# Per-expert loops of ScalarE, GpSimd, VectorE and TensorE moved onto one shared peeled schedule, with the closing layer-norm loop on VectorE peeled as well

A Trainium2 kernel in raw Bass, reviewed for correctness before it was run.

## The reference

~~~python
import numpy as np
import jax
import jax.numpy as jnp
def _softmax(x, axis=-1):
    return jax.nn.softmax(x, axis=axis)
def _gelu(x):
    return jax.nn.gelu(x, approximate=True)
def _silu(x):
    return jax.nn.silu(x)
def _sigmoid(x):
    return jax.nn.sigmoid(x)
def _layernorm(x, axis=-1, eps=1e-05):
    m = jnp.mean(x, axis=axis, keepdims=True)
    v = jnp.var(x, axis=axis, keepdims=True)
    return (x - m) / jnp.sqrt(v + eps)
def _scatter_add(tgt, idx, src, axis=0):
    return tgt.at[idx].add(src)
def _segment_sum(src, seg, n):
    return jax.ops.segment_sum(src, seg, n)
kernel_name = 'mk_sandwich_d1_jaxref_r4_62c996'
def setup_inputs(seed: int=0):
    np.random.seed(seed)
    _w = jnp.asarray
    def _L0_attn_setup():
        import jax, jax.numpy as jnp
        import numpy as np
        B, N, D_MODEL, HEADS, DFF, M = (4, 1024, 256, 16, 1024, 64)
        DH = D_MODEL // HEADS
        EPS_K = 0.0001
        LN_EPS = 1e-05
        def softmax_kernel(x, proj, is_query):
            norm = x.shape[-1] ** (-0.25)
            ratio = proj.shape[0] ** (-0.5)
            xp = jnp.einsum('bhnd,md->bhnm', x * norm, proj)
            diag = jnp.sum(jnp.square(x), axis=-1, keepdims=True) * 0.5 * (norm * norm)
            if is_query:
                stab = jnp.max(xp, axis=-1, keepdims=True)
            else:
                stab = jnp.max(xp, axis=(-1, -2), keepdims=True)
            return ratio * (jnp.exp(xp - diag - stab) + EPS_K)
        def layer_norm(x, g, b):
            mu = jnp.mean(x, axis=-1, keepdims=True)
            var = jnp.mean(jnp.square(x - mu), axis=-1, keepdims=True)
            return (x - mu) * jax.lax.rsqrt(var + LN_EPS) * g + b
        key = jax.random.key(seed)
        ks = jax.random.split(key, 12)
        s = 0.02
        return {'video': jax.random.normal(ks[0], (B, N, D_MODEL), jnp.float32), 'Wq': jax.random.normal(ks[1], (D_MODEL, D_MODEL), jnp.float32) * s, 'bq': jnp.zeros((D_MODEL,), jnp.float32), 'Wk': jax.random.normal(ks[2], (D_MODEL, D_MODEL), jnp.float32) * s, 'bk': jnp.zeros((D_MODEL,), jnp.float32), 'Wv': jax.random.normal(ks[3], (D_MODEL, D_MODEL), jnp.float32) * s, 'bv': jnp.zeros((D_MODEL,), jnp.float32), 'Wo': jax.random.normal(ks[4], (D_MODEL, D_MODEL), jnp.float32) * s, 'bo': jnp.zeros((D_MODEL,), jnp.float32), 'proj': jax.random.normal(ks[5], (M, DH), jnp.float32), 'W1': jax.random.normal(ks[6], (DFF, D_MODEL), jnp.float32) * s, 'b1': jnp.zeros((DFF,), jnp.float32), 'W2': jax.random.normal(ks[7], (D_MODEL, DFF), jnp.float32) * s, 'b2': jnp.zeros((D_MODEL,), jnp.float32), 'g2': jnp.ones((D_MODEL,), jnp.float32), 'be2': jnp.zeros((D_MODEL,), jnp.float32), 'g3': jnp.ones((D_MODEL,), jnp.float32), 'be3': jnp.zeros((D_MODEL,), jnp.float32)}
    _L0_attn_in = _L0_attn_setup()
    def _L0_ffn_setup():
        import jax, jax.numpy as jnp
        import numpy as np
        B, S, D = (4, 1024, 256)
        DD = 4 * D
        N_EXPERTS = 8
        CAPACITY = 1.0
        LN_EPS = 1e-05
        key = jax.random.key(seed)
        ks = jax.random.split(key, 8)
        s1 = 1.0 / np.sqrt(D)
        s2 = 1.0 / np.sqrt(DD)
        return {'x': jax.random.normal(ks[0], (B, S, D), jnp.float32), 'gate_w': jax.random.normal(ks[1], (N_EXPERTS, D), jnp.float32) * 0.02, 'ln_w': jnp.ones((D,), jnp.float32), 'ln_b': jnp.zeros((D,), jnp.float32), 'fc1s': jax.random.normal(ks[2], (N_EXPERTS, DD, D), jnp.float32) * s1, 'b1s': jax.random.normal(ks[3], (N_EXPERTS, DD), jnp.float32) * s1, 'fc2s': jax.random.normal(ks[4], (N_EXPERTS, D, DD), jnp.float32) * s2, 'b2s': jax.random.normal(ks[5], (N_EXPERTS, D), jnp.float32) * s2}
    _L0_ffn_in = _L0_ffn_setup()
    _d = {'L0_attn_video': _L0_attn_in['video'], 'L0_attn_Wq': _L0_attn_in['Wq'], 'L0_attn_bq': _L0_attn_in['bq'], 'L0_attn_Wk': _L0_attn_in['Wk'], 'L0_attn_bk': _L0_attn_in['bk'], 'L0_attn_Wv': _L0_attn_in['Wv'], 'L0_attn_bv': _L0_attn_in['bv'], 'L0_attn_Wo': _L0_attn_in['Wo'], 'L0_attn_bo': _L0_attn_in['bo'], 'L0_attn_proj': _L0_attn_in['proj'], 'L0_attn_W1': _L0_attn_in['W1'], 'L0_attn_b1': _L0_attn_in['b1'], 'L0_attn_W2': _L0_attn_in['W2'], 'L0_attn_b2': _L0_attn_in['b2'], 'L0_attn_g2': _L0_attn_in['g2'], 'L0_attn_be2': _L0_attn_in['be2'], 'L0_attn_g3': _L0_attn_in['g3'], 'L0_attn_be3': _L0_attn_in['be3'], 'L0_ffn_gate_w': _L0_ffn_in['gate_w'], 'L0_ffn_ln_w': _L0_ffn_in['ln_w'], 'L0_ffn_ln_b': _L0_ffn_in['ln_b'], 'L0_ffn_fc1s': _L0_ffn_in['fc1s'], 'L0_ffn_b1s': _L0_ffn_in['b1s'], 'L0_ffn_fc2s': _L0_ffn_in['fc2s'], 'L0_ffn_b2s': _L0_ffn_in['b2s']}
    _x0 = _d['L0_attn_video']
    _d['L0_attn_video'] = jax.random.normal(jax.random.fold_in(jax.random.key(seed), 1), (8, 512, 256), dtype=_x0.dtype)
    del _x0
    return _d
def reference(L0_attn_video, L0_attn_Wq, L0_attn_bq, L0_attn_Wk, L0_attn_bk, L0_attn_Wv, L0_attn_bv, L0_attn_Wo, L0_attn_bo, L0_attn_proj, L0_attn_W1, L0_attn_b1, L0_attn_W2, L0_attn_b2, L0_attn_g2, L0_attn_be2, L0_attn_g3, L0_attn_be3, L0_ffn_gate_w, L0_ffn_ln_w, L0_ffn_ln_b, L0_ffn_fc1s, L0_ffn_b1s, L0_ffn_fc2s, L0_ffn_b2s):
    def _L0_attn_ref(video, Wq, bq, Wk, bk, Wv, bv, Wo, bo, proj, W1, b1, W2, b2, g2, be2, g3, be3):
        import jax, jax.numpy as jnp
        import numpy as np
        B, N, D_MODEL, HEADS, DFF, M = (4, 1024, 256, 16, 1024, 64)
        DH = D_MODEL // HEADS
        EPS_K = 0.0001
        LN_EPS = 1e-05
        def softmax_kernel(x, proj, is_query):
            norm = x.shape[-1] ** (-0.25)
            ratio = proj.shape[0] ** (-0.5)
            xp = jnp.einsum('bhnd,md->bhnm', x * norm, proj)
            diag = jnp.sum(jnp.square(x), axis=-1, keepdims=True) * 0.5 * (norm * norm)
            if is_query:
                stab = jnp.max(xp, axis=-1, keepdims=True)
            else:
                stab = jnp.max(xp, axis=(-1, -2), keepdims=True)
            return ratio * (jnp.exp(xp - diag - stab) + EPS_K)
        def layer_norm(x, g, b):
            mu = jnp.mean(x, axis=-1, keepdims=True)
            var = jnp.mean(jnp.square(x - mu), axis=-1, keepdims=True)
            return (x - mu) * jax.lax.rsqrt(var + LN_EPS) * g + b
        b, n, d = video.shape
        split = lambda t: t.reshape(b, n, HEADS, DH).transpose(0, 2, 1, 3)
        q = split(video @ Wq.T + bq)
        k = split(video @ Wk.T + bk)
        v = split(video @ Wv.T + bv)
        qp = softmax_kernel(q, proj, is_query=True)
        kp = softmax_kernel(k, proj, is_query=False)
        k_sum = jnp.sum(kp, axis=2)
        denom = jnp.einsum('bhnm,bhm->bhn', qp, k_sum)
        ctx = jnp.einsum('bhnm,bhnd->bhmd', kp, v)
        out = jnp.einsum('bhnm,bhmd->bhnd', qp, ctx) / denom[..., None]
        attn = out.transpose(0, 2, 1, 3).reshape(b, n, d) @ Wo.T + bo
        x = layer_norm(video + attn, g2, be2)
        ff = jax.nn.relu(x @ W1.T + b1) @ W2.T + b2
        return layer_norm(x + ff, g3, be3)
    def _L0_ffn_ref(x, gate_w, ln_w, ln_b, fc1s, b1s, fc2s, b2s):
        import jax, jax.numpy as jnp
        import numpy as np
        B, S, D = (4, 1024, 256)
        DD = 4 * D
        N_EXPERTS = 8
        CAPACITY = 1.0
        LN_EPS = 1e-05
        og_shape = x.shape
        d = og_shape[-1]
        xf = x.reshape(-1, d)
        bs = xf.shape[0]
        n = gate_w.shape[0]
        k = int(bs * CAPACITY) // n
        scores = jax.nn.softmax(xf @ gate_w.T, axis=-1)
        vals, idx = jax.lax.top_k(scores.T, k)
        kept_w = vals.T
        kept_idx = idx.T
        flat_idx = kept_idx.reshape(-1)
        y = xf[flat_idx].reshape(k, n, d)
        mu = y.mean(-1, keepdims=True)
        var = ((y - mu) ** 2).mean(-1, keepdims=True)
        y = (y - mu) * jax.lax.rsqrt(var + LN_EPS) * ln_w + ln_b
        h = jnp.einsum('knd,nfd->knf', y, fc1s) + b1s
        h = jax.nn.gelu(h, approximate=True)
        out = jnp.einsum('knf,ndf->knd', h, fc2s) + b2s
        out = out * kept_w[..., None]
        xf = xf.at[flat_idx].add(out.reshape(k * n, d))
        return xf.reshape(og_shape)
    x = L0_attn_video
    x = x + _layernorm(_L0_attn_ref(_layernorm(x, axis=-1), L0_attn_Wq, L0_attn_bq, L0_attn_Wk, L0_attn_bk, L0_attn_Wv, L0_attn_bv, L0_attn_Wo, L0_attn_bo, L0_attn_proj, L0_attn_W1, L0_attn_b1, L0_attn_W2, L0_attn_b2, L0_attn_g2, L0_attn_be2, L0_attn_g3, L0_attn_be3), axis=-1)
    x = x + _layernorm(_L0_ffn_ref(_layernorm(x, axis=-1), L0_ffn_gate_w, L0_ffn_ln_w, L0_ffn_ln_b, L0_ffn_fc1s, L0_ffn_b1s, L0_ffn_fc2s, L0_ffn_b2s), axis=-1)
    return x
_drawn_inputs = setup_inputs
def setup_inputs(seed=0):
    import zlib
    import numpy as np
    out = dict(_drawn_inputs(seed))
    spreads = {'L0_attn_bq': (0.0, 2.0),
     'L0_attn_bk': (0.0, 2.0),
     'L0_attn_bv': (0.0, 0.525),
     'L0_attn_bo': (0.0, 0.1),
     'L0_attn_b1': (0.0, 0.361),
     'L0_attn_b2': (0.0, 0.1),
     'L0_attn_g2': (1.0, 0.2),
     'L0_attn_be2': (0.0, 0.1),
     'L0_attn_g3': (1.0, 0.2),
     'L0_attn_be3': (0.0, 0.1),
     'L0_ffn_ln_w': (1.0, 0.6),
     'L0_ffn_ln_b': (0.0, 0.8)}
    factors = {'L0_attn_Wq': 64.0,
     'L0_attn_Wk': 64.0,
     'L0_attn_Wv': 8.0,
     'L0_attn_Wo': 3.702,
     'L0_attn_proj': 64.0,
     'L0_ffn_b1s': 8.0,
     'L0_ffn_b2s': 26.312}
    for name, (base, spread) in spreads.items():
        noise = np.random.default_rng([zlib.crc32(name.encode()), seed]).standard_normal(out[name].shape)
        drawn = base * np.exp(spread * noise) if base else spread * noise
        out[name] = jnp.asarray(drawn.astype(out[name].dtype))
    for name, factor in factors.items():
        out[name] = (out[name] * factor).astype(out[name].dtype)
    return out
~~~

## The kernel before

This version passed the check below.

Parts that the change does not touch are left out, as marked.

~~~python
from contextlib import ExitStack
import numpy as np
import concourse.bass as bass
from concourse import mybir
ALU = mybir.AluOpType
ACT = mybir.ActivationFunctionType
F32 = mybir.dt.float32
BF16 = mybir.dt.bfloat16
I32 = mybir.dt.int32
U32 = mybir.dt.uint32
AX_X = mybir.AxisListType.X
RMAX = bass.bass_isa.ReduceOp.max
P = 128
B, N, D = 8, 512, 256
T = B * N
TT = N // P
C = D // P
H, DH, M = 16, 16, 64
G = 2
HG = H // G
PAIRS = H // 2
FF = 1024
FC = FF // P
EPS_K = 1e-4
N_CONST = 12
N_SEL = 15
LN_EPS = 1e-5
LNS = 6
NORM = DH ** -0.25
E = 8
KEEP = T // E
SEG = P // E
SEGW = T // SEG
ROW = D + E
GT = KEEP // P
ROUNDS, CANDS = 10, 7
SA, SB = 32, 16
SR = P // SA
M_JOBS, M_SLOTS = 12, 4
J_MX, J_MH, J_MY = 0, 2, 10
A_JOBS, X_JOBS, F_JOBS = 26, 12, 16
(J_XT, J_K, J_Q, J_V, J_DK, J_DQ, J_CTX, J_KSUM, J_CTXT, J_OUT, J_OT, J_AT, J_WO) = (
    0, 2, 4, 6, 8, 10, 12, 13, 14, 15, 18, 22, 24)
J_XK, J_XQ, J_TQ = 0, 4, 8
J_X2T, J_H, J_Y, J_XFT, J_G = 0, 2, 10, 12, 14
def wait(eng, sem, value):
    if isinstance(value, int) and value <= 0:
        return
    eng.wait_ge(sem, value)
class Steps:
    def __init__(self, eng, sem, per, i):
        self.eng, self.sem, self.per, self.i, self.n = eng, sem, per, i, 0
    def put(self, ins):
        ins.then_inc(self.sem, 1)
        self.n += 1
    def sync(self):
        self.eng.wait_ge(self.sem, self.i * self.per + self.n)
    def link(self, ins):
        self.put(ins)
# ... lines 60 to 62 left out
def build(nc, video, WqT, bq, WkT, bk, WvT, bv, WoT, bo, projT, W1T, b1, W2T, b2, g2, be2, g3, be3,
          gateT, ln_w, ln_b, fc1T, b1s, fc2T, b2s, out, stop=None):
    with ExitStack() as ctx:
        def sb(name, shape, dt=F32):
            return ctx.enter_context(nc.sbuf_tensor(name, shape, dt))
        def sem(name):
            return ctx.enter_context(nc.semaphore(name))
        pA = [ctx.enter_context(nc.psum_tensor(f"pA{s}", [P, 512], F32)) for s in range(2)]
        pX = [ctx.enter_context(nc.psum_tensor(f"pX{s}", [P, 2, 512], F32)) for s in range(2)]
        pF = [ctx.enter_context(nc.psum_tensor(f"pF{s}", [P, 512], F32)) for s in range(2)]
        pM = [pX[k // 2][:, k % 2, :] for k in range(4)]
        x1_d = nc.dram_tensor("x1_scratch", (T, D), F32, kind="Internal").ap()
        acc_d = nc.dram_tensor("acc_scratch", (T, D), F32, kind="Internal").ap()
        row_d = nc.dram_tensor("row_scratch", (T, ROW), F32, kind="Internal").ap()
# ... lines 77 to 209 left out
        x1_out, xf_out, y_out, sc_out = sem("x1_out"), sem("xf_out"), sem("y_out"), sem("sc_out")
        dve_n, dve_a, dve_f = sem("dve_n"), sem("dve_a"), sem("dve_f")
        sel_const, sel_step, s_turned, s_ready = sem("sel_const"), sem("sel_step"), sem("s_turned"), sem("s_ready")
        cnt_ready, tot_ready, dve_s = sem("cnt_ready"), sem("tot_ready"), sem("dve_s")
        pair_ready, off_ready, place_ready, place_turned = sem("pair_ready"), sem("off_ready"), sem("place_ready"), sem("place_turned")
        onehot_ready, ids_ready, rbd_ready, spread_ready, idx_ready = (
            sem("onehot_ready"), sem("ids_ready"), sem("rbd_ready"), sem("spread_ready"), sem("idx_ready"))
        m_ready, xgT_ready, he_ready, yo_ready = sem("m_ready"), sem("xgT_ready"), sem("he_ready"), sem("yo_ready")
        w1e_in, w2e_in, b1e_in, b2e_in = sem("w1e_in"), sem("w2e_in"), sem("b1e_in"), sem("b2e_in")
        idxg_ready, idxs_ready, b1cur_ready, wnext_ready, wcur_ready = (
            sem("idxg_ready"), sem("idxs_ready"), sem("b1cur_ready"), sem("wnext_ready"), sem("wcur_ready"))
        gathered, scattered, og_ready = sem("gathered"), sem("scattered"), sem("og_ready")
        acc_in = [sem(f"acc_in{k}") for k in range(2)]
        x1_in = [sem(f"x1_in{k}") for k in range(2)]
        out_done = [sem(f"out_done{k}") for k in range(2)]
        stl_ready, vl_ready, vel_ready, rl_ready, nl_ready, ol_ready = (
            sem("stl_ready"), sem("vl_ready"), sem("vel_ready"), sem("rl_ready"), sem("nl_ready"), sem("ol_ready"))
        STEPS_N, STEPS_A, STEPS_F = 1, 13, 16
        SEL_STEPS = 4
        vid_d = video.rearrange("(b t p) d -> b p t d", t=TT, p=P)
        x1_t = x1_d.rearrange("(b t p) d -> b p t d", t=TT, p=P)
        acc_t = acc_d.rearrange("(b t p) d -> b p t d", t=TT, p=P)
        row_t = row_d.rearrange("(b t p) r -> b p t r", t=TT, p=P)
        def batches(eng, body):
            body(0, None)
            body(1, 0)
            with eng.Fori(2, B - 1) as i:
                body(i, i - 1)
            body(B - 1, B - 2)
            body(None, B - 1)
        out_t = out.rearrange("(b t p) d -> b p t d", t=TT, p=P)
        waits_met = sem("waits_met")
        def settled(eng):
            eng.sem_inc(waits_met, 1)
        block = ctx.enter_context(nc.Block())
        @block.sync
        def _(sp):
            def load_x(i):
                wait(sp, xn_ready, i * TT)
                sp.dma_start(xin[:], vid_d[i]).then_inc(xin_in, 16)
            def body(i, f):
                if i is not None and not (isinstance(i, int) and i == B - 1):
                    load_x(i + 1)
                if f is not None:
                    wait(sp, x1_ready, f)
                    sp.dma_start(xres[:], vid_d[f]).then_inc(xres_in, 16)
                    for ready, done, dst, src in ((x1_ready, x1_out, x1_t[f], x1[:]), (xf_ready, xf_out, acc_t[f], xf[:]),
                                                  (y_ready, y_out, row_t[f][:, :, 0:D], y[:]),
                                                  (sc_ready, sc_out, row_t[f][:, :, D:ROW], sct[:])):
                        sp.wait_ge(ready, f + 1)
                        sp.dma_start(dst, src).then_inc(done, 16)
            load_x(0)
            for w, src in ((wk, WkT), (wq, WqT), (wv, WvT)):
                sp.dma_start(w[:], src.rearrange("(c p) n -> p c n", p=P)).then_inc(w_in, 16)
            for w, src in ((wo, WoT), (w1, W1T), (w2, W2T)):
                sp.dma_start(w[:], src.rearrange("(c p) n -> p c n", p=P)).then_inc(wff_in, 16)
            batches(sp, body)
            if stop != "x1":
                sp.dma_start(b1e[:], b1s).then_inc(b1e_in, 16)
                def load_expert(e):
                    wait(sp, m_ready, (e - 1) * M_JOBS + J_MY)
                    sp.dma_start(w1e[:], fc1T[e].rearrange("(c p) n -> p c n", p=P)).then_inc(w1e_in, 16)
                    wait(sp, m_ready, e * M_JOBS)
                    sp.dma_start(w2e[:], fc2T[e].rearrange("(c p) n -> p c n", p=P)).then_inc(w2e_in, 16)
                    wait(sp, yo_ready, e * 2)
                    sp.dma_start(b2cur[:], b2s[e].partition_broadcast(P)).then_inc(b2e_in, 16)
                sp.wait_ge(f_ready, (B - 1) * F_JOBS + J_Y + 2)
                load_expert(0)
                with sp.Fori(1, E) as e:
                    load_expert(e)
                for s in (x1_out, xf_out, y_out, sc_out):
# ... lines 281 to 290 left out
                last(1, 1, 0)
                with sp.Fori(0, B // 2 - 1) as j2:
                    for k in range(2):
                        put(j2 * 2 + k, k)
                        last(j2 * 2 + k + 2, k, 0)
                for k in range(2):
                    put(B - 2 + k, k)
# ... lines 298 to 305 left out
        def _(act):
            act.dma_start(bqk[:, 0, :], bq).then_inc(w_in, 16)
            act.dma_start(bqk[:, 1, :], bk).then_inc(w_in, 16)
            act.dma_start(bv_b[:], bv.partition_broadcast(P)).then_inc(w_in, 16)
            act.dma_start(bo_b[:], bo.partition_broadcast(P)).then_inc(w_in, 16)
            act.wait_ge(const_ready, 2)
            for g in range(HG):
                act.dma_start(projbd[DH * g:DH * g + DH, M * g:M * g + M], projT).then_inc(wproj_in, 16)
            for c in range(C):
                act.dma_start(gate[:, c, 0:E], gateT[c * P:(c + 1) * P, :]).then_inc(wff_in, 16)
            act.dma_start(b1c[:], b1).then_inc(wff_in, 16)
            for dst, src in ((b2_b, b2), (g2_b, g2), (be2_b, be2), (g3_b, g3), (be3_b, be3), (lnw_b, ln_w), (lnb_b, ln_b)):
                act.dma_start(dst[:], src.partition_broadcast(P)).then_inc(wff_in, 16)
            def take_a(i, n, dst, func, done, **kw):
                act.wait_ge(a_ready, i * A_JOBS + n + 1)
                nc.scalar.activation(dst, pA[n % 2][:], func, **kw).then_inc(done, 1)
            def take_f(f, n, dst, func, done, **kw):
                act.wait_ge(f_ready, f * F_JOBS + n + 1)
                nc.scalar.activation(dst, pF[n % 2][:], func, **kw).then_inc(done, 1)
            def xk_copy(i, t):
                act.wait_ge(x_ready, i * X_JOBS + J_XK + t + 1)
                nc.scalar.activation(kp[:, t, :], pX[t % 2][:].rearrange("p a b -> p (a b)"), ACT.Copy).then_inc(xk_ready, 1)
            def squares(i, m):
                wait(act, dg_ready, i * 4 + m - 1)
                take_a(i, J_DK + m, sq[:, m % 2].rearrange("p a b -> p (a b)"), ACT.Square, sq_ready)
            def relu(f, n):
                take_f(f, J_H + n, h[:, n, :], ACT.Relu, h_ready, bias=b1c[:, n:n + 1])
            def exps(i, t):
                act.wait_ge(ks_ready, i * TT + t + 1)
                nc.scalar.activation(kp[:, t, :], kp[:, t, :], ACT.Exp).then_inc(ke_ready, 1)
                act.wait_ge(qs_ready, i * TT + t + 1)
                nc.scalar.activation(qe[:, t, :], qe[:, t, :], ACT.Exp).then_inc(qe_ready, 1)
            def body(i, f):
                if i is not None:
                    for c in range(C):
# ... lines 341 to 365 left out
                if i is not None:
                    for n in range(2):
                        act.wait_ge(a_ready, i * A_JOBS + J_CTX + n + 1)
                        nc.scalar.activation(cs[:, n, :], pA[n][:, 0:G * P], ACT.Copy).then_inc(cs_ready, 1)
                    for n in range(TT):
                        act.wait_ge(x_ready, i * X_JOBS + J_TQ + n + 1)
                        nc.scalar.activation(qp[:, 2 * n, :], pX[n % 2][:, 0, :], ACT.Identity, bias=epsk_c[:, 0:1]).then_inc(qpa_ready, 1)
                    for n in range(3):
                        take_a(i, J_OUT + n, oT[:, n, :], ACT.Copy, oT_ready)
                    for c in range(C):
                        take_a(i, J_AT + c, aT[:, c, :], ACT.Copy, aT_ready)
                if f is not None:
                    for c in range(C):
                        take_f(f, J_XFT + c, x2T[:, c, :], ACT.Copy, xfT_ready)
                    act.wait_ge(ls_ready, f + 1)
                    nc.scalar.activation(lg[:], lg[:], ACT.Exp).then_inc(le_ready, 1)
            act.wait_ge(w_in, 16 * 7)
            act.wait_ge(wff_in, 16 * 13)
            act.wait_ge(const_ready, N_CONST)
            batches(act, body)
            if stop == "x1":
                return
            def take_m(e, n, dst, func, done, **kw):
                act.wait_ge(m_ready, e * M_JOBS + n + 1)
                nc.scalar.activation(dst, pM[n % M_SLOTS], func, **kw).then_inc(done, 1)
            def turned(e):
                for c in range(C):
                    take_m(e, J_MX + c, xgT[:, c, :], ACT.Copy, xgT_ready)
            def expert(e, more):
                act.wait_ge(b1cur_ready, e + 1)
                for n in range(FC):
                    take_m(e, J_MH + n, h[:, n, :], ACT.Gelu_apprx_tanh, he_ready, bias=b1cur[:, n:n + 1])
                if more:
                    turned(e + 1)
            turned(0)
            with act.Fori(0, E - 1) as e:
                expert(e, True)
            expert(E - 1, False)
        @block.gpsimd
        def _(pool):
            nc.gpsimd.memset(projbd[:], 0.0).then_inc(const_ready, 1)
            nc.gpsimd.memset(gate[:], 0.0).then_inc(const_ready, 1)
            nc.gpsimd.memset(ident[:], 0.0).then_inc(const_step, 1)
            pool.wait_ge(const_step, 1)
            nc.gpsimd.affine_select(out=ident[:], in_=ident[:], compare_op=ALU.not_equal, fill=1.0, base=0,
                                    pattern=[[-1, P]], channel_multiplier=1).then_inc(const_ready, 1)
            nc.gpsimd.memset(ones32[:], 1.0).then_inc(const_ready, 1)
            nc.gpsimd.memset(mhalf[:], -0.5).then_inc(const_ready, 1)
            nc.gpsimd.memset(epsk_c[:], EPS_K).then_inc(const_ready, 1)
            nc.gpsimd.memset(headmask[:], 0.0).then_inc(const_step, 1)
            nc.gpsimd.memset(denmask[:], 0.0).then_inc(const_step, 1)
            pool.wait_ge(const_step, 3)
            for k in range(2):
                rows = slice(M * k, M * k + M)
                nc.gpsimd.memset(headmask[rows, DH * k:DH * k + DH], 1.0).then_inc(const_ready, 1)
                for g in range(G):
                    nc.gpsimd.memset(denmask[rows, 4 * g:4 * g + 4, 2 * g + k:2 * g + k + 1], 1.0).then_inc(const_ready, 1)
            def selection_constants():
                nc.gpsimd.memset(ones_row[:], 1.0).then_inc(sel_const, 1)
                nc.gpsimd.memset(zero4[:], 0.0).then_inc(sel_const, 1)
                nc.gpsimd.memset(Rbd[:], 0.0).then_inc(sel_const, 1)
                for k in range(CANDS):
                    nc.gpsimd.memset(step[:, k:k + 1], (k + 1) << 27).then_inc(sel_const, 1)
                nc.gpsimd.memset(thr[:], 0).then_inc(sel_const, 1)
                for m in (blockones, blockbelow, spread, rmask):
                    nc.gpsimd.memset(m[:], 1.0).then_inc(sel_step, 1)
                nc.gpsimd.iota(iota_row[:], [[1, SA]], base=0, channel_multiplier=0).then_inc(sel_step, 1)
                pool.wait_ge(sel_step, 5)
                def keep_where(m, view, pattern, base, mult, n):
# ... lines 435 to 464 left out
            def root(k, i):
# ... lines 466 to 469 left out
                nc.gpsimd.tensor_tensor(rstd[k][:], ve[k][:], mhalf[:], ALU.pow).then_inc(rstd_ready[k], 1)
            def body(i, f):
                if f is not None:
                    root(1, f)
# ... lines 474 to 489 left out
                if f is not None:
                    for k in (2, 3, 4):
                        root(k, f)
                if i is not None and not (isinstance(i, int) and i == B - 1):
                    root(0, i + 1)
                if f is not None:
                    root(5, f)
            pool.wait_ge(w_in, 16 * 7)
            pool.wait_ge(wff_in, 16 * 13)
            root(0, 0)
            selection_constants()
            batches(pool, body)
            if stop == "x1":
                return
            def gather(e):
                pool.wait_ge(idxg_ready, e + 1)
                settled(pool)
                for g in range(GT):
                    pool.indirect_dma_start(xg[:, g, :], None, row_d, bass.IndirectOffsetOnAxis(ap=idx_g[:, g:g + 1], axis=0)
                                            ).then_inc(gathered, 16)
            def scatter(e):
                wait(pool, scattered, e * 16 * GT)
                pool.wait_ge(idxs_ready, e + 1)
                for g in range(GT):
                    pool.wait_ge(og_ready, e * GT + g + 1)
                    settled(pool)
                    pool.indirect_dma_start(acc_d, bass.IndirectOffsetOnAxis(ap=idx_s[:, g:g + 1], axis=0), og[:, g, :], None,
                                            compute_op=ALU.add).then_inc(scattered, 16)
            for s in (xf_out, y_out, sc_out):
                pool.wait_ge(s, 16 * B)
            gather(0)
            with pool.Fori(0, E - 1) as e:
                gather(e + 1)
                scatter(e)
            scatter(E - 1)
            def last(j, k):
                pool.wait_ge(vl_ready, j + 1)
                settled(pool)
                nc.gpsimd.tensor_scalar(vel[:, k], mvl[:, k, :, 1], LN_EPS, None, ALU.add).then_inc(vel_ready, 1)
                pool.wait_ge(vel_ready, j + 1)
                nc.gpsimd.tensor_tensor(rsl[:, k], vel[:, k], mhalf[:], ALU.pow).then_inc(rl_ready, 1)
            with pool.Fori(0, B // 2) as j2:
                for k in range(2):
                    last(j2 * 2 + k, k)
        @block.vector
        def _(dve):
            dve.wait_ge(wproj_in, 16 * HG)
            nc.vector.tensor_scalar(projbd[:], projbd[:], NORM, None, ALU.mult).then_inc(proj_ready, 1)
            dve.wait_ge(w_in, 16 * 7)
            dve.wait_ge(wff_in, 16 * 13)
            dve.wait_ge(const_ready, N_CONST)
            def over_tiles(row):
                return row[:].unsqueeze(1).to_broadcast([P, TT, D])
            def stats(k, steps, src):
                for t in range(TT):
                    ins = nc.vector.bn_stats(st[k][:, t, :], src[:, t, :])
                steps.link(ins)
                settled(dve)
                for t in range(TT):
                    ins = nc.vector.bn_aggr(mv[k][:, t, :], st[k][:, t, :])
                ins.then_inc(var_ready[k], 1)
            def normed(k, i, dst, src):
                dve.wait_ge(rstd_ready[k], i + 1)
                for t in range(TT):
                    ins = nc.vector.tensor_scalar(dst[:, t, :], src[:, t, :], mv[k][:, t, 0:1], rstd[k][:, t:t + 1],
                                                  ALU.subtract, ALU.mult)
# ... lines 556 to 583 left out
            def q_sub(i, t, steps):
# ... lines 585 to 589 left out
                nc.vector.tensor_tensor(qe[:, t, :].rearrange("p (h m) -> p h m", m=M), xq,
                                        qbias[:, t, :].unsqueeze(2).to_broadcast([P, H, M]), ALU.subtract).then_inc(qs_ready, 1)
            def body(i, f):
                if f is not None:
                    sf = Steps(dve, dve_f, STEPS_F, f)
# ... lines 595 to 697 left out
            ln1(0)
            batches(dve, body)
            if stop == "x1":
                return
# ... lines 702 to 705 left out
            def search(rd):
# ... lines 707 to 717 left out
                ss.end()
            with dve.Fori(0, ROUNDS) as rd:
                search(rd)
            t0 = SEL_STEPS * ROUNDS
# ... lines 722 to 748 left out
                    nc.vector.tensor_tensor(oneA[:, c, ss_], dig_a[:, c, :, ss_].rearrange("p e s -> p s e").unsqueeze(3).to_broadcast([P, 4, E, SA]),
                                            iota_row[:].unsqueeze(1).unsqueeze(1).to_broadcast([P, 4, E, SA]), ALU.is_equal)
                    done.link(nc.vector.tensor_tensor(oneB[:, c, ss_, :, 0, :], dig_b[:, c, :, ss_].rearrange("p e s -> p s e").unsqueeze(3).to_broadcast([P, 4, E, SB]),
                                            iota_row[:, 0:SB].unsqueeze(1).unsqueeze(1).to_broadcast([P, 4, E, SB]), ALU.is_equal))
                    nc.vector.tensor_tensor(oneB[:, c, ss_, :, 1, :], oneB[:, c, ss_, :, 0, :],
                                            tilef[:, c, ss_].unsqueeze(2).unsqueeze(3).to_broadcast([P, 4, E, SB]), ALU.mult)
                    done.sync()
                    done.link(nc.vector.tensor_scalar(oneB[:, c, ss_, :, 0, :], oneB[:, c, ss_, :, 0, :], pcol[:, 0:1], None, ALU.mult))
                    nc.vector.tensor_scalar(zero4[:], zero4[:], 0.0, None, ALU.mult).then_inc(onehot_ready, 1)
            dve.wait_ge(ids_ready, 1)
            for k in range(2):
                for q in range(4):
                    ins = nc.vector.tensor_copy(Rbd[SA * q:SA * q + SA, k, q, :],
                                                pX[0][SA * q:SA * q + SA, k, 2 * SB * q:2 * SB * (q + 1)])
            ins.then_inc(rbd_ready, 1)
            dve.wait_ge(spread_ready, 1)
            done.link(nc.vector.tensor_tensor(idm[:], pX[1][:, 0, 0:E * 2 * SB].rearrange("p (x r g) -> p x r g", r=SR, g=GT),
                                              rmask[:].unsqueeze(1).unsqueeze(3).to_broadcast([P, E * 2, SR, GT]), ALU.mult))
            done.link(nc.vector.tensor_reduce(idf[:].rearrange("p e k g -> p (e k) g"), idm[:].rearrange("p x r g -> p x g r"), AX_X, ALU.add))
            nc.vector.scalar_tensor_tensor(out=idx[:], in0=idf[:, :, 1, :], scalar=float(P), in1=idf[:, :, 0, :], op0=ALU.mult,
                                           op1=ALU.add).then_inc(idx_ready, 1)
            dve.wait_ge(idx_ready, 1)
            def idx_for_gather(e):
                wait(dve, gathered, e * 16 * GT)
                nc.vector.tensor_tensor(idx_g[:], idx[:, bass.ds(e, 1), :].rearrange("p a g -> p (a g)"), zero4[:, 0:GT], ALU.add).then_inc(idxg_ready, 1)
            def next_weights(e):
                dve.wait_ge(gathered, (e + 1) * 16 * GT)
                wait(dve, wcur_ready, e)
                nc.vector.tensor_tensor(wnext[:], xg[:, :, bass.ds(e + D, 1)].rearrange("p g a -> p (g a)"), zero4[:, 0:GT], ALU.add).then_inc(wnext_ready, 1)
            def expert(e, more):
                if more:
                    idx_for_gather(e + 1)
                dve.wait_ge(wnext_ready, e + 1)
                wait(dve, og_ready, e * GT)
                nc.vector.tensor_copy(wcur[:], wnext[:]).then_inc(wcur_ready, 1)
                wait(dve, scattered, e * 16 * GT)
                nc.vector.tensor_tensor(idx_s[:], idx[:, bass.ds(e, 1), :].rearrange("p a g -> p (a g)"), zero4[:, 0:GT], ALU.add).then_inc(idxs_ready, 1)
                dve.wait_ge(b2e_in, 16 * (e + 1))
                dve.wait_ge(wcur_ready, e + 1)
                for m in range(2):
                    dve.wait_ge(m_ready, e * M_JOBS + J_MY + m + 1)
                    nc.vector.tensor_tensor(og[:, 2 * m:2 * m + 2, :], pM[(J_MY + m) % M_SLOTS].rearrange("p (a b) -> p a b", a=2),
                                            b2cur[:].unsqueeze(1).to_broadcast([P, 2, D]), ALU.add).then_inc(yo_ready, 1)
                    dve.wait_ge(yo_ready, e * 2 + m + 1)
                    for g in (2 * m, 2 * m + 1):
                        nc.vector.tensor_scalar(og[:, g, :], og[:, g, :], wcur[:, g:g + 1], None, ALU.mult).then_inc(og_ready, 1)
                    if m == 0 and more:
                        next_weights(e + 1)
            def biases(e):
                wait(dve, he_ready, e * FC)
                nc.vector.tensor_tensor(b1cur[:], b1e[:, bass.ds(e, 1), :].rearrange("p a n -> p (a n)"), zero4[:], ALU.add).then_inc(b1cur_ready, 1)
            dve.wait_ge(b1e_in, 16)
            idx_for_gather(0)
            biases(0)
            next_weights(0)
            with dve.Fori(0, E - 1) as e:
                dve.wait_ge(m_ready, e * M_JOBS + J_MX + 2)
                expert(e, True)
                biases(e + 1)
            expert(E - 1, False)
            def last(j, k, j2):
                dve.wait_ge(acc_in[k], 16 * (j2 + 1))
                for t in range(TT):
                    ins = nc.vector.bn_stats(stl[:, k, t, :], acc_s[:, k, t, :])
                ins.then_inc(stl_ready, 1)
                dve.wait_ge(stl_ready, j + 1)
                settled(dve)
                for t in range(TT):
                    ins = nc.vector.bn_aggr(mvl[:, k, t, :], stl[:, k, t, :])
                ins.then_inc(vl_ready, 1)
            def last2(j, k, j2):
                dve.wait_ge(rl_ready, j + 1)
                for t in range(TT):
                    ins = nc.vector.tensor_scalar(acc_s[:, k, t, :], acc_s[:, k, t, :], mvl[:, k, t, 0:1], rsl[:, k, t:t + 1],
                                                  ALU.subtract, ALU.mult)
                ins.then_inc(nl_ready, 1)
                dve.wait_ge(nl_ready, j + 1)
                dve.wait_ge(x1_in[k], 16 * (j2 + 1))
                wait(dve, out_done[k], 16 * j2)
                nc.vector.tensor_tensor(o_s[:, k], acc_s[:, k], x1_s[:, k], ALU.add).then_inc(ol_ready, 1)
            with dve.Fori(0, B // 2) as j2:
                for k in range(2):
                    last(j2 * 2 + k, k, j2)
                for k in range(2):
                    last2(j2 * 2 + k, k, j2)
        @block.tensor
        def _(pe):
            a_taker = ([(xT_ready, 2, c) for c in range(2)] + [(kT_ready, 2, c) for c in range(2)] + [(qT_ready, 2, c) for c in range(2)]
                       + [(v_ready, 2, m) for m in range(2)] + [(sq_ready, 4, m) for m in range(4)] + [(cs_ready, 2, m) for m in range(2)]
                       + [(cx_ready, 2, 1)] + [(oT_ready, 3, m) for m in range(3)] + [(at_ready, 4, t) for t in range(4)]
                       + [(aT_ready, 2, c) for c in range(2)] + [(r_ready, 2, m) for m in range(2)])
            f_taker = ([(x2T_ready, 2, c) for c in range(2)] + [(h_ready, FC, n) for n in range(FC)] + [(z_ready, 2, m) for m in range(2)]
                       + [(xfT_ready, 2, c) for c in range(2)] + [(lg_ready, 2, m) for m in range(2)])
            assert len(a_taker) == A_JOBS and len(f_taker) == F_JOBS
            def slot(takers, jobs, i, n):
                if n < 2:
                    s, per, k = takers[jobs + n - 2]
                    wait(pe, s, (i - 1) * per + k + 1)
                else:
                    s, per, k = takers[n - 2]
                    wait(pe, s, i * per + k + 1)
            def slot_a(i, n):
                slot(a_taker, A_JOBS, i, n)
                return pA[n % 2]
            def slot_f(f, n):
                slot(f_taker, F_JOBS, f, n)
                return pF[n % 2]
            def slot_x(i, n):
                if n < 2:
                    wait(pe, qpa_ready, (i - 1) * TT + TT - 1 + n)
                    wait(pe, qpv_ready, (i - 1) * TT + TT - 1 + n)
                elif n < 6:
                    pe.wait_ge(xk_ready, i * TT + n - 1)
                elif n < 10:
                    pe.wait_ge(qs_ready, i * TT + n - 5)
                else:
                    pe.wait_ge(qpa_ready, i * TT + n - 9)
# ... lines 866 to 885 left out
            def features(i, n, src, t):
                s = slot_x(i, n)
                for g in range(G):
                    ins = nc.tensor.matmul(s[:, g, :], src[:, g, tok(t)], projbd[:], start=True, stop=True)
                ins.then_inc(x_ready, 1)
            def turn_heads(i, m, src):
# ... lines 892 to 899 left out
            def ff_out(f, m):
                pe.wait_ge(h_ready, (f + 1) * FC)
                s = slot_f(f, J_Y + m)
                by_tokens(s, h, w2, m, FC).then_inc(f_ready, 1)
            def body(i, f):
                att, ff = i is not None, f is not None
                if att:
# ... lines 907 to 972 left out
                if att:
# ... lines 974 to 976 left out
                    for g in range(G):
                        s = slot_a(i, J_OUT + g)
                        for q in range(4):
                            ins = nc.tensor.matmul(s[32 * q:32 * q + 32, :], ctxbd[:, 4 * g + q, :], qp[:, 4 * g + q, :],
                                                   start=True, stop=True, tile_position=(0, 32 * q))
                        ins.then_inc(a_ready, 1)
                    s = slot_a(i, J_OUT + 2)
# ... lines 984 to 1015 left out
            pe.wait_ge(wff_in, 16 * 13)
            batches(pe, body)
            if stop == "x1":
                return
# ... lines 1020 to 1024 left out
            ins.then_inc(s_turned, 1)
            with pe.Fori(0, ROUNDS) as rd:
                pe.wait_ge(cnt_ready, (rd + 1) * CANDS)
                nc.tensor.matmul(pA[1][:, 0:CANDS], blockones[:], cnt[:], start=True, stop=True).then_inc(tot_ready, 1)
            pe.wait_ge(pair_ready, 1)
            pe.wait_ge(s_ready, 1)
            nc.tensor.matmul(pA[0][:, 0:2], blockbelow[:], pair_cnt[:], start=True, stop=True)
            nc.tensor.matmul(pA[0][:, 2:3], blockones[:], pair_cnt[:, 0:1], start=True, stop=True).then_inc(off_ready, 1)
            pe.wait_ge(place_ready, 1)
            for c in range(C):
# ... lines 1035 to 1042 left out
                        first, final = n == 1 and s_ == 0, c == C - 1 and s_ == SEG - 1
                        for k in range(2):
                            ins = nc.tensor.matmul(pX[0][:, k, 0:P], oneA[:, c, s_, 4 * k:4 * k + 4, :].rearrange("p e a -> p (e a)"),
                                                   oneB[:, c, s_, 4 * k:4 * k + 4].rearrange("p e k b -> p (e k b)"), start=first, stop=final)
            ins.then_inc(ids_ready, 1)
            pe.wait_ge(rbd_ready, 1)
            for k in range(2):
                ins = nc.tensor.matmul(pX[1][:, 0, tok(k)], spread[:], Rbd[:, k].rearrange("p q b -> p (q b)"), start=True, stop=True)
            ins.then_inc(spread_ready, 1)
            pe.wait_ge(idx_ready, 1)
            m_taker = ([(xgT_ready, 2, c) for c in range(2)] + [(he_ready, FC, n) for n in range(FC)] + [(yo_ready, 2, m) for m in range(2)])
            def slot_m(e, n):
                s, per, k = m_taker[(n - M_SLOTS) % M_JOBS]
                wait(pe, s, (e if n >= M_SLOTS else e - 1) * per + k + 1)
                return pM[n % M_SLOTS]
            def turn_rows(e):
                pe.wait_ge(gathered, (e + 1) * 16 * GT)
                for c in range(C):
                    turn_tokens(slot_m(e, J_MX + c), xg, c).then_inc(m_ready, 1)
            def expert(e, more):
                pe.wait_ge(w1e_in, 16 * (e + 1))
                pe.wait_ge(xgT_ready, (e + 1) * C)
                for n in range(FC):
                    by_features(slot_m(e, J_MH + n), w1e, xgT, n, C).then_inc(m_ready, 1)
                pe.wait_ge(w2e_in, 16 * (e + 1))
                pe.wait_ge(he_ready, (e + 1) * FC)
                for m in range(2):
                    by_tokens(slot_m(e, J_MY + m), h, w2e, m, FC).then_inc(m_ready, 1)
                if more:
                    turn_rows(e + 1)
            turn_rows(0)
            expert(0, True)
            with pe.Fori(1, E - 1) as e:
                expert(e, True)
            expert(E - 1, False)
_COL = lambda a: a.reshape(-1, P).T
_LAYOUT = {
    "video": ("L0_attn_video", lambda a: a.reshape(T, D)),
    "WqT": ("L0_attn_Wq", lambda a: a.T), "bq": ("L0_attn_bq", _COL),
    "WkT": ("L0_attn_Wk", lambda a: a.T), "bk": ("L0_attn_bk", _COL),
    "WvT": ("L0_attn_Wv", lambda a: a.T), "bv": ("L0_attn_bv", None),
    "WoT": ("L0_attn_Wo", lambda a: a.T), "bo": ("L0_attn_bo", None),
    "projT": ("L0_attn_proj", lambda a: a.T),
    "W1T": ("L0_attn_W1", lambda a: a.T), "b1": ("L0_attn_b1", _COL),
    "W2T": ("L0_attn_W2", lambda a: a.T), "b2": ("L0_attn_b2", None),
    "g2": ("L0_attn_g2", None), "be2": ("L0_attn_be2", None),
    "g3": ("L0_attn_g3", None), "be3": ("L0_attn_be3", None),
    "gateT": ("L0_ffn_gate_w", lambda a: a.T),
    "ln_w": ("L0_ffn_ln_w", None), "ln_b": ("L0_ffn_ln_b", None),
    "fc1T": ("L0_ffn_fc1s", lambda a: a.transpose(0, 2, 1)),
    "b1s": ("L0_ffn_b1s", lambda a: a.reshape(E, FC, P).transpose(2, 0, 1)),
    "fc2T": ("L0_ffn_fc2s", lambda a: a.transpose(0, 2, 1)),
    "b2s": ("L0_ffn_b2s", None),
}
def kernel(**inputs):
    import concourse.bacc as bacc
    from concourse.bass_utils import run_bass_kernel_spmd
    nc = bacc.Bacc("TRN2", target_bir_lowering=False, num_devices=1)
    arrays, args = {}, []
    for name, (source, layout) in _LAYOUT.items():
        a = np.asarray(inputs[source])
        a = np.ascontiguousarray(layout(a) if layout else a)
        arrays[name] = a
        args.append(nc.dram_tensor(name, a.shape, mybir.dt.from_np(a.dtype), kind="ExternalInput").ap())
    out = nc.dram_tensor("out", (T, D), F32, kind="ExternalOutput").ap()
    build(nc, *args, out)
# ... lines 1109 to 1111 left out
~~~

## The change

The four engines that work through the eight experts each had their own loop shape. A helper `experts(eng, body)` now gives them one: trip 0 in straight line, trips 1 to `E - 2` in a hardware loop, and the last trip in straight line with `more` false. Work that stood beside the expert body in the VectorE and GpSimd loops moves into it under `if more`. The final VectorE loop over pairs of batches is peeled the same way, so waits whose target is zero in the first trip are not emitted.

~~~diff
--- before.py
+++ after.py
@@ -237,8 +237,13 @@
                 body(i, i - 1)
             body(B - 1, B - 2)
             body(None, B - 1)
         out_t = out.rearrange("(b t p) d -> b p t d", t=TT, p=P)
+        def experts(eng, body):
+            body(0, True)
+            with eng.Fori(1, E - 1) as e:
+                body(e, True)
+            body(E - 1, False)
         waits_met = sem("waits_met")
         def settled(eng):
             eng.sem_inc(waits_met, 1)
         block = ctx.enter_context(nc.Block())
@@ -397,11 +402,9 @@
                     take_m(e, J_MH + n, h[:, n, :], ACT.Gelu_apprx_tanh, he_ready, bias=b1cur[:, n:n + 1])
                 if more:
                     turned(e + 1)
             turned(0)
-            with act.Fori(0, E - 1) as e:
-                expert(e, True)
-            expert(E - 1, False)
+            experts(act, expert)
         @block.gpsimd
         def _(pool):
             nc.gpsimd.memset(projbd[:], 0.0).then_inc(const_ready, 1)
             nc.gpsimd.memset(gate[:], 0.0).then_inc(const_ready, 1)
@@ -517,12 +520,13 @@
                                             compute_op=ALU.add).then_inc(scattered, 16)
             for s in (xf_out, y_out, sc_out):
                 pool.wait_ge(s, 16 * B)
             gather(0)
-            with pool.Fori(0, E - 1) as e:
-                gather(e + 1)
+            def expert(e, more):
+                if more:
+                    gather(e + 1)
                 scatter(e)
-            scatter(E - 1)
+            experts(pool, expert)
             def last(j, k):
                 pool.wait_ge(vl_ready, j + 1)
                 settled(pool)
                 nc.gpsimd.tensor_scalar(vel[:, k], mvl[:, k, :, 1], LN_EPS, None, ALU.add).then_inc(vel_ready, 1)
@@ -776,8 +780,9 @@
                 wait(dve, wcur_ready, e)
                 nc.vector.tensor_tensor(wnext[:], xg[:, :, bass.ds(e + D, 1)].rearrange("p g a -> p (g a)"), zero4[:, 0:GT], ALU.add).then_inc(wnext_ready, 1)
             def expert(e, more):
                 if more:
+                    dve.wait_ge(m_ready, e * M_JOBS + J_MX + 2)
                     idx_for_gather(e + 1)
                 dve.wait_ge(wnext_ready, e + 1)
                 wait(dve, og_ready, e * GT)
                 nc.vector.tensor_copy(wcur[:], wnext[:]).then_inc(wcur_ready, 1)
@@ -793,20 +798,18 @@
                     for g in (2 * m, 2 * m + 1):
                         nc.vector.tensor_scalar(og[:, g, :], og[:, g, :], wcur[:, g:g + 1], None, ALU.mult).then_inc(og_ready, 1)
                     if m == 0 and more:
                         next_weights(e + 1)
+                if more:
+                    biases(e + 1)
             def biases(e):
                 wait(dve, he_ready, e * FC)
                 nc.vector.tensor_tensor(b1cur[:], b1e[:, bass.ds(e, 1), :].rearrange("p a n -> p (a n)"), zero4[:], ALU.add).then_inc(b1cur_ready, 1)
             dve.wait_ge(b1e_in, 16)
             idx_for_gather(0)
             biases(0)
             next_weights(0)
-            with dve.Fori(0, E - 1) as e:
-                dve.wait_ge(m_ready, e * M_JOBS + J_MX + 2)
-                expert(e, True)
-                biases(e + 1)
-            expert(E - 1, False)
+            experts(dve, expert)
             def last(j, k, j2):
                 dve.wait_ge(acc_in[k], 16 * (j2 + 1))
                 for t in range(TT):
                     ins = nc.vector.bn_stats(stl[:, k, t, :], acc_s[:, k, t, :])
@@ -825,13 +828,16 @@
                 dve.wait_ge(nl_ready, j + 1)
                 dve.wait_ge(x1_in[k], 16 * (j2 + 1))
                 wait(dve, out_done[k], 16 * j2)
                 nc.vector.tensor_tensor(o_s[:, k], acc_s[:, k], x1_s[:, k], ALU.add).then_inc(ol_ready, 1)
-            with dve.Fori(0, B // 2) as j2:
+            def two_batches(j2):
                 for k in range(2):
                     last(j2 * 2 + k, k, j2)
                 for k in range(2):
                     last2(j2 * 2 + k, k, j2)
+            two_batches(0)
+            with dve.Fori(1, B // 2) as j2:
+                two_batches(j2)
         @block.tensor
         def _(pe):
             a_taker = ([(xT_ready, 2, c) for c in range(2)] + [(kT_ready, 2, c) for c in range(2)] + [(qT_ready, 2, c) for c in range(2)]
                        + [(v_ready, 2, m) for m in range(2)] + [(sq_ready, 4, m) for m in range(4)] + [(cs_ready, 2, m) for m in range(2)]
@@ -1070,12 +1076,9 @@
                     by_tokens(slot_m(e, J_MY + m), h, w2e, m, FC).then_inc(m_ready, 1)
                 if more:
                     turn_rows(e + 1)
             turn_rows(0)
-            expert(0, True)
-            with pe.Fori(1, E - 1) as e:
-                expert(e, True)
-            expert(E - 1, False)
+            experts(pe, expert)
 _COL = lambda a: a.reshape(-1, P).T
 _LAYOUT = {
     "video": ("L0_attn_video", lambda a: a.reshape(T, D)),
     "WqT": ("L0_attn_Wq", lambda a: a.T), "bq": ("L0_attn_bq", _COL),
~~~

## The check

The check is the build for the chip, then a run in the instruction-level simulator with its race detector on. The run must end, and the outputs must be finite and agree with the reference within bounds. The ways it can end:

A. it passes
B. a data race: two accesses to the same memory (SBUF, PSUM or DRAM) that nothing orders, a PSUM bank conflict among them
C. a semaphore race: a wait that different increments can meet, or an increment or clear that is not ordered with a wait and can change what the wait sees
D. deadlock or hang: instructions wait on each other for ever, whether the build finds the cycle, the simulator stops, or the run times out
E. NaN or inf turns up in an output or on the way
F. wrong values: finite, but they differ from the reference by more than the check allows
G. a read of memory that was never written or still holds another tile's data, or an access out of bounds
H. the build refuses the kernel: no space, an operand or instruction that the hardware rules do not allow, or a check of the builder such as low-precision accumulation
I. the chip stops the program with an error

## The review, before the run

The change should leave each engine's dynamic instruction order as it was, so each stream is compared trip by trip.

**Trip counts (E = 8).** `body(0, True)`, `Fori(1, 7)` and `body(7, False)` give 0, then 1..6, then 7.
- TensorE had exactly this shape before, so it is unchanged.
- ScalarE ran `Fori(0, 7)` and then 7, so the sequence is the same. `turned(0)` stays in front and `turned(e + 1)` covers 1..7.
- GpSimd runs `gather(0)`, then gather 1..7 paired with scatter 0..6, then `scatter(7)`. That makes 8 gathers and 8 scatters, as before.
- VectorE runs `idx_for_gather`, `next_weights` and `biases` for 0 up front and for 1..7 under `more`. Trip 7 has no `m_ready` guard and no `biases`, as before.

**Reuse of `xg`, the place that deserves the least trust.** `gather(e + 1)` overwrites `xg`, which TensorE turns and VectorE reads in `next_weights(e)`.
- The guard `dve.wait_ge(m_ready, e * M_JOBS + J_MX + 2)` moved into `expert`, still ahead of `idx_for_gather(e + 1)`.
- For e = 0 it waits for 2, meaning both transposes are done. VectorE then writes `idx_g` and raises `idxg_ready` to 2, and GpSimd waits for 2 before gathering.
- The `wnext` read precedes the `idx_g` write in VectorE's FIFO, as it did before.
- `idx_g` itself is rewritten only after `gathered` reaches 64·(e + 1).
- Trip 7 issues no gather, so it needs no guard.

**Waits that disappear.** `wait()` drops an integer target of 0 or less. The peeled trips therefore lose five zero targets:
- `scattered >= 0`, once on GpSimd and once on VectorE;
- `og_ready >= 0`;
- `out_done[k] >= 0`, for k = 0 and 1.

In the old loops these were register waits with value 0, already met and ordering nothing. `idx_s`, `wcur` and `o_s` have no earlier user among the operations those waits protect. From e = 1 or j2 = 1 the real targets (64, 4, 16) are still emitted.

**`b1cur`.** `biases(e + 1)` waits for `he_ready >= (e + 1) * FC`, so all eight Gelu reads of expert e are done. It is still the last thing in the trip. ScalarE waits for `b1cur_ready >= e + 1`.

**Cycle check, trip 0.**
- VectorE needs `m_ready` 2 from `turn_rows(0)`, which needs `gathered` 64 from `gather(0)`.
- The products need `he_ready` 8, which ScalarE produces after `biases(0)`.
- `next_weights(1)` needs `gathered` 128. GpSimd issues that gather before `scatter(0)`, after an `idx_g` write earlier in the same VectorE trip.
- `turn_rows(1)` comes after TensorE's second product. No cycle exists.

**`wnext`, `wcur`, `og`.** `next_weights(1)` waits for `wcur_ready` 1 before overwriting `wnext`. The `og` writes of expert e + 1 follow `scattered >= 64·(e + 1)`. Both are unchanged.

**PSUM.** `slot_m` and the `pM[n % M_SLOTS]` rotation are untouched. 12 jobs over 4 slots keeps the phase equal in every trip.

**Closing loop.** `two_batches(0)` plus `Fori(1, 4)` gives j = 0..7, matching GpSimd's `Fori(0, 4)` with two `last` calls per trip. `stl_ready`, `vl_ready`, `rl_ready` and `nl_ready` each get 8 increments against targets 1..8. Both `last` calls precede both `last2` calls, as before.

**Build.**
- `bass.ds` with an integer start was already used by `idx_for_gather(0)`, `next_weights(0)` and `expert(E - 1, False)`.
- `biases` is defined after `expert` but before `experts(dve, expert)` runs, so the closure resolves.
- No new buffer, semaphore or concurrent loop register appears.

**ScalarE tables.** The Trainium skill's "ScalarE: Activation LUTs" says a compiler pass loads the table before each activation that needs it. Straight-line Gelu already existed in the old last trip.

**Numerics.** No operand, dtype or order of arithmetic changes.

Chances: A 0.93, B 0.02, C 0.01, D 0.015, E 0.003, F 0.008, G 0.004, H 0.008, I 0.002.

Forecast: A

## The result

The version passed the check.

## Which parts matter

Each of these was run through the same check:

- the change without its part at lines 780 to 780 (from `idx_for_gather(e + 1)`) of the kernel before: failed with a data race ("RaceCondition: Single-core race (core 0) / WRITE(xg) without proper synchronization with prior op READ(xg) which is PE instruction #2259, but this WRITE is only synchronized with PE instructions through #2258. The current op is SDMA packets on SWDGE queue 0 (qPoolDynamic) engines 0,1,2,3,4,5,6,7,8,9,10,11,12,13,14,15 (#4 on engine 0). / Prior Instruction I-4296 :  PE Matmult wait:S[gathered]>=64 out=[dt.float32@pX0_set:[[1024, 128], [1, 128]]] in=[dt.float32@ident_set:[[128, 128], [1, 128]], dt.float32@xg_set:[[1056, 128], [1, 128]]] start_tensor_calc=Tr")
- the change without its part at lines 797 to 808 (from `def biases(e):`) of the kernel before: passed the check

## Why

**The guard on `xg`.** `gather(e + 1)` on GpSimd overwrites `xg`, and `turn_rows(e)` on TensorE reads it.

The order comes from one line that the change moved into VectorE's `expert`: `dve.wait_ge(m_ready, e * M_JOBS + J_MX + 2)`. It stands directly before `idx_for_gather(e + 1)`. That call raises `idxg_ready`, and `gather` waits for it with `pool.wait_ge(idxg_ready, e + 1)`.

The target is 12·e + 2. At trip 0 it is 2, which is the count after the two `turn_tokens` jobs of `turn_rows(0)`.

**The run without the guard.** With the part at line 780 left out, the wait was gone altogether, because the other VectorE part had removed it from the loop. The check then failed with "WRITE(xg) without proper synchronization with prior op READ(xg)".

The read named there carries `wait:S[gathered]>=64`. `turn_rows(e)` waits for (e + 1)·16·4, so 64 can only be `turn_rows(0)`. The conflicting write comes from the SWDGE queue; in the code it must be a later gather, as `gather(0)` lands before that read. The remaining waits tie the write to TensorE only "through #2258", one instruction before the read.

**No other wait covers it.** `idx_for_gather(e + 1)` also waits for `gathered`, but that says only that the earlier rows have landed.

In later trips the previous trip's last `m_ready` wait reaches (e − 1)·12 + 10 + 2 = 12·e. The guard needs 12·e + 2, so the two `turn_tokens` jobs of `turn_rows(e)` would be uncovered there too. This is a count from the code; the tool message shows only the first read.

**The other half of the move.** With the part at lines 797 to 808 left out, VectorE kept its old loop. The guard then stood both in the loop and in `expert`, and `biases(e + 1)` stayed in the loop. That passed.

A duplicated monotone wait is harmless, and VectorE need not share the other engines' loop shape. In both forms the order of its other instructions and the counts are the same.

**Zero targets dropped in the peeled trips.** `wait` returns early for an integer that is 0 or less. Trip 0 therefore emits no wait on `scattered` (GpSimd and VectorE) or `og_ready`, and the first `two_batches` emits none on `out_done`. In the old loops those waits had value 0 in the first trip and ordered nothing.

For `acc_d`, the first scatter still follows `pool.wait_ge(s, 16 * B)` over `xf_out`, `y_out` and `sc_out`.

**Counts.** The helper runs 0, 1 to 6, and 7. GpSimd still issues gathers 0 to 7 and scatters 0 to 7. Making `gather(e + 1)` unconditional in the new `expert` would have asked for a ninth gather, whose `idxg_ready` target of 9 is never reached (not run).

**What is not settled.** No run leaves out the ScalarE, GpSimd or TensorE part, or the `two_batches` peel, on its own. That they are safe rests on the trip counts and on the whole version passing. Whether the peeling saves time is not shown.

## On a chip

No run on a chip is shown. The Trainium skill's "DMA: Bandwidth & Descriptors" says an accumulating DMA can lose additions if another write to the same bytes is in flight; the code answers this with `wait(pool, scattered, e * 16 * GT)` before each later expert's scatter, and whether the simulator would expose such a loss is not shown.

## The review in hindsight

The forecast was right, and the place it trusted least was the one that the first run with a part left out showed to be needed.

The deciding step was "The guard `dve.wait_ge(m_ready, e * M_JOBS + J_MX + 2)` moved into `expert`, still ahead of `idx_for_gather(e + 1)`." The review followed it through `idxg_ready` to the gather, with the number for trip 0. Take that line out and the detector reports exactly the `xg` read and write that the review paired.

Its list of five vanished zero targets also matches the code. It worked the guard's number only for trip 0. Counting 12·e + 2 against the previous trip's 12·e would have shown that the guard is needed in every later trip that gathers. That is an omission in detail, not an error.

## What to carry to other kernels

When a loop's guard wait moves into the function the loop calls, check that it was added in one place as well as removed in the other, and that it still precedes the release of the overwriting DMA. Here losing it raced on the gather buffer, while having it twice passed. A wait showing that the earlier gather has landed does not show that another engine has finished reading the buffer; look for the wait on the reader's own count.
